# Order of context conversions and PSUM evictions on VectorE in the cross-attention phase

A Trainium2 kernel in raw Bass, reviewed for correctness before it was run.

## The reference

~~~python
import numpy as np
import jax
import jax.numpy as jnp
def _softmax(x, axis=-1):
    return jax.nn.softmax(x, axis=axis)
def _gelu(x):
    return jax.nn.gelu(x, approximate=True)
def _silu(x):
    return jax.nn.silu(x)
def _sigmoid(x):
    return jax.nn.sigmoid(x)
def _layernorm(x, axis=-1, eps=1e-05):
    m = jnp.mean(x, axis=axis, keepdims=True)
    v = jnp.var(x, axis=axis, keepdims=True)
    return (x - m) / jnp.sqrt(v + eps)
def _scatter_add(tgt, idx, src, axis=0):
    return tgt.at[idx].add(src)
def _segment_sum(src, seg, n):
    return jax.ops.segment_sum(src, seg, n)
kernel_name = 'mk_xattn_ffn_d1_seqx_r2_a8d380'
def setup_inputs(seed: int=0):
    np.random.seed(seed)
    _w = jnp.asarray
    def _rec_inputs():
        import jax
        import jax.numpy as jnp
        _rk = jax.random.key(seed)
        x = -0.000125 + 0.9999 * jax.random.normal(jax.random.fold_in(_rk, 1), (2, 1024, 2048), jnp.float32)
        _lenS = 1024 - jax.random.randint(jax.random.fold_in(_rk, 7), (2,), 0, max(1, 1024 // 4) + 1, jnp.int32)
        _lenS2 = 2048 - jax.random.randint(jax.random.fold_in(_rk, 8), (2,), 0, max(1, 2048 // 4) + 1, jnp.int32)
        _ctx_4096P = jax.random.normal(jax.random.fold_in(_rk, 11), (2, 16, 2048), jnp.float32)
        _ctx_4096c = jax.random.dirichlet(jax.random.fold_in(_rk, 511), 0.3 * jnp.ones((16,), jnp.float32), (2, 2048))
        _ctx_4096t = jnp.einsum('bsk,bkd->bsd', _ctx_4096c, _ctx_4096P)
        _ctx_4096t = _ctx_4096t * jax.lax.rsqrt(jnp.mean(jnp.square(_ctx_4096t)) + 1e-12) * 0.953939
        ctx_4096 = -5.72187e-05 + 0.999849 * (_ctx_4096t + 0.3 * jax.random.normal(jax.random.fold_in(_rk, 611), (2, 2048, 2048), jnp.float32))
        return (x, ctx_4096)
    x, ctx_4096 = _rec_inputs()
    def _L0_xattn_setup():
        import jax, jax.numpy as jnp
        import numpy as np
        QMIN = 0.0
        QMAX = 255.0
        def fake_quant(x, scale, zp):
            s = scale.reshape(())
            z = zp.reshape(())
            q = jnp.clip(jnp.round(x / s + z), QMIN, QMAX)
            return (q - z) * s
        key = jax.random.key(seed)
        k1, k2 = jax.random.split(key)
        B, M, K, N = (4, 1024, 2048, 2048)
        x1 = jax.random.normal(k1, (B, M, K), dtype=jnp.float32)
        x2 = jax.random.normal(k2, (B, K, N), dtype=jnp.float32)
        x1_scale = jnp.full((1,), 8.0 / 255.0, dtype=jnp.float32)
        x1_zp = jnp.full((1,), 128.0, dtype=jnp.float32)
        x2_scale = jnp.full((1,), 8.0 / 255.0, dtype=jnp.float32)
        x2_zp = jnp.full((1,), 128.0, dtype=jnp.float32)
        return {'x1': x1, 'x2': x2, 'x1_scale': x1_scale, 'x1_zp': x1_zp, 'x2_scale': x2_scale, 'x2_zp': x2_zp}
    _L0_xattn_all = _L0_xattn_setup()
    _L0_xattn_in = {k: v for k, v in _L0_xattn_all.items() if k in ('x1_scale', 'x1_zp', 'x2_scale', 'x2_zp')}
    del _L0_xattn_all
    def _L0_ffn_setup():
        import jax, jax.numpy as jnp
        import numpy as np
        B, T, D_IN, D_OUT = (8, 1024, 2048, 2048)
        N_LORAS, RANK = (16, 32)
        SCALING = 1.0
        key = jax.random.key(seed)
        ks = jax.random.split(key, 8)
        std = 1.0 / D_IN ** 0.5
        x = jax.random.normal(ks[0], (B, T, D_IN), dtype=jnp.float32)
        idx = jax.random.randint(ks[1], (B,), 0, N_LORAS)
        gate = jax.nn.one_hot(idx, N_LORAS, dtype=jnp.float32)
        kernel = jax.random.normal(ks[2], (D_IN, D_OUT), dtype=jnp.float32) * std
        bias = jnp.zeros((D_OUT,), dtype=jnp.float32)
        lora_A = jax.random.normal(ks[3], (N_LORAS, RANK, D_IN), dtype=jnp.float32) * std
        lora_B = jax.random.normal(ks[4], (N_LORAS, D_OUT, RANK), dtype=jnp.float32) * 0.01
        lora_A_shared = jax.random.normal(ks[5], (RANK, D_IN), dtype=jnp.float32) * std
        lora_B_shared = jax.random.normal(ks[6], (D_OUT, RANK), dtype=jnp.float32) * 0.01
        return {'x': x, 'gate': gate, 'kernel': kernel, 'bias': bias, 'lora_A': lora_A, 'lora_B': lora_B, 'lora_A_shared': lora_A_shared, 'lora_B_shared': lora_B_shared}
    _L0_ffn_all = _L0_ffn_setup()
    _L0_ffn_in = {k: v for k, v in _L0_ffn_all.items() if k in ('gate', 'kernel', 'bias', 'lora_A', 'lora_B', 'lora_A_shared', 'lora_B_shared')}
    del _L0_ffn_all
    return {'x': x, 'ctx_4096': ctx_4096, 'L0_xattn_x1_scale': _L0_xattn_in['x1_scale'], 'L0_xattn_x1_zp': _L0_xattn_in['x1_zp'], 'L0_xattn_x2_scale': _L0_xattn_in['x2_scale'], 'L0_xattn_x2_zp': _L0_xattn_in['x2_zp'], 'L0_ffn_gate': _L0_ffn_in['gate'], 'L0_ffn_kernel': _L0_ffn_in['kernel'], 'L0_ffn_bias': _L0_ffn_in['bias'], 'L0_ffn_lora_A': _L0_ffn_in['lora_A'], 'L0_ffn_lora_B': _L0_ffn_in['lora_B'], 'L0_ffn_lora_A_shared': _L0_ffn_in['lora_A_shared'], 'L0_ffn_lora_B_shared': _L0_ffn_in['lora_B_shared']}
def reference(x, ctx_4096, L0_xattn_x1_scale, L0_xattn_x1_zp, L0_xattn_x2_scale, L0_xattn_x2_zp, L0_ffn_gate, L0_ffn_kernel, L0_ffn_bias, L0_ffn_lora_A, L0_ffn_lora_B, L0_ffn_lora_A_shared, L0_ffn_lora_B_shared):
    import jax
    import jax.numpy as jnp
    def _L0_xattn_ref(x1, x2, x1_scale, x1_zp, x2_scale, x2_zp):
        import jax, jax.numpy as jnp
        import numpy as np
        QMIN = 0.0
        QMAX = 255.0
        def fake_quant(x, scale, zp):
            s = scale.reshape(())
            z = zp.reshape(())
            q = jnp.clip(jnp.round(x / s + z), QMIN, QMAX)
            return (q - z) * s
        q1 = fake_quant(x1, x1_scale, x1_zp)
        q2 = fake_quant(x2, x2_scale, x2_zp)
        return jnp.matmul(q1, q2)
    def _L0_ffn_ref(x, gate, kernel, bias, lora_A, lora_B, lora_A_shared, lora_B_shared):
        import jax, jax.numpy as jnp
        import numpy as np
        B, T, D_IN, D_OUT = (8, 1024, 2048, 2048)
        N_LORAS, RANK = (16, 32)
        SCALING = 1.0
        base_out = jnp.matmul(x, kernel) + bias
        b = gate.shape[0]
        x_flat = x.reshape(b, -1, x.shape[-1])
        A_eff = jnp.einsum('bn,nri->bri', gate, lora_A)
        B_eff = jnp.einsum('bn,nor->bor', gate, lora_B)
        Ax = jnp.einsum('bri,bti->btr', A_eff, x_flat)
        delta_flat = jnp.einsum('bor,btr->bto', B_eff, Ax)
        Ax_s = jnp.einsum('ri,bti->btr', lora_A_shared, x_flat)
        delta_flat = delta_flat + jnp.einsum('or,btr->bto', lora_B_shared, Ax_s)
        delta = delta_flat.reshape(x.shape[:-1] + (kernel.shape[-1],))
        return base_out + (SCALING * delta).astype(base_out.dtype)
    x = x + _L0_xattn_ref(_layernorm(x, axis=-1), ctx_4096, L0_xattn_x1_scale, L0_xattn_x1_zp, L0_xattn_x2_scale, L0_xattn_x2_zp)
    x = x + _L0_ffn_ref(_layernorm(x, axis=-1), L0_ffn_gate, L0_ffn_kernel, L0_ffn_bias, L0_ffn_lora_A, L0_ffn_lora_B, L0_ffn_lora_A_shared, L0_ffn_lora_B_shared)
    return x
_drawn_inputs = setup_inputs
def setup_inputs(seed=0):
    import zlib
    import numpy as np
    out = dict(_drawn_inputs(seed))
    spreads = {'L0_ffn_bias': (0.0, 2.0)}
    factors = {'L0_ffn_gate': 8.0,
     'L0_ffn_lora_A': 8.0,
     'L0_ffn_lora_B': 8.0,
     'L0_ffn_lora_A_shared': 29.247,
     'L0_ffn_lora_B_shared': 29.643,
     'L0_ffn_kernel': 8.0}
    for name, (base, spread) in spreads.items():
        noise = np.random.default_rng([zlib.crc32(name.encode()), seed]).standard_normal(out[name].shape)
        drawn = base * np.exp(spread * noise) if base else spread * noise
        out[name] = jnp.asarray(drawn.astype(out[name].dtype))
    for name, factor in factors.items():
        out[name] = (out[name] * factor).astype(out[name].dtype)
    return out
~~~

## The kernel before

This version passed the check below.

Parts that the change does not touch are left out, as marked.

~~~python
from contextlib import ExitStack
import concourse.bass as bass
from concourse import mybir
F32 = mybir.dt.float32
F16 = mybir.dt.float16
BF16 = mybir.dt.bfloat16
I32 = mybir.dt.int32
ALU = mybir.AluOpType
ACT = mybir.ActivationFunctionType
AX = mybir.AxisListType
RED = bass.bass_isa.ReduceOp
P = 128
ROUND = 1.5 * 2.0 ** 23
CENTRE = 127.0
ONES = 2.0 ** 5
COL_SCALE = 2.0 ** -16
EPS = 1e-5
Y_SCALE = 2.0 ** 9
A_TOP = 2.0 ** 3
P_SCALE = 2.0 ** -9
W_TOP = 2.0 ** 13
TINY = 2.0 ** -40
EXPONENT = 0x7F800000
def build(nc, x, ctx_in, par, w, bias, lora_a, lora_b, lora_as, lora_bs, out):
    NBATCH, TOK, D = x.shape
    KT = D // P
    TILES = TOK // P
    NW = 512
    NBLK = D // NW
    NG = 4
    GU = KT // NG
    NGATE = par.shape[1] - 4
    RANK = lora_bs.shape[0]
    NQ = lora_a.shape[2]
    GPB = NGATE // NBATCH
    GT = TOK // GPB
    TPG = GT // P
    RQ = RANK // NQ
    GQ = RQ * NGATE
    R2 = 2 * RANK
    ag_scratch = nc.dram_tensor("ag_scratch", (P, NGATE, KT, RANK), F32, kind="Internal").ap()
    a_scratch = nc.dram_tensor("a_scratch", (NGATE, P, KT, 2 * R2), F16, kind="Internal").ap()
    q_scratch = nc.dram_tensor("q_scratch", (TILES, P, D), BF16, kind="Internal").ap()
    bg_scratch = nc.dram_tensor("bg_scratch", (RANK, NGATE, D), F32, kind="Internal").ap()
# ... lines 45 to 50 left out
    with ExitStack() as es:
        def sb(name, shape, dt):
            return es.enter_context(nc.sbuf_tensor(name, shape, dt))
        def sem(name):
            return es.enter_context(nc.semaphore(name))
# ... lines 56 to 68 left out
        psum = es.enter_context(nc.psum_tensor("psum", [P, 8, NW], F32))
# ... lines 70 to 82 left out
        KC = KT // NBLK
# ... lines 84 to 116 left out
        RC = sc[:, 30:38]
        RSUM0 = 38
        RSUM = sc[:, RSUM0:RSUM0 + TILES]
        MV = sc[:, 46:48]
        WMX = sc[:, 48:48 + NG]
# ... lines 122 to 124 left out
        BMX = sc[:, 60:60 + NBLK + 1]
# ... lines 126 to 128 left out
        AMX = sc[:, 112:112 + 4]
# ... lines 130 to 205 left out
        X_USES = NBLK * NG - 2
        PER_B = X_USES + NBLK * (NG + 2)
        MAXED = 2
        def first_use(b, maxed):
            return b * (PER_B + maxed * (NBLK - 1))
        def place1(b, j, g, maxed):
            return first_use(b, maxed) + (g if isinstance(j, int) and j == 0 else j * NG + (g - 2))
        def place2(b, j, m, maxed):
            own = 0 if b else maxed
# ... lines 215 to 243 left out
        CB = TILES - 1
        ax_bank = [TILES - 1, TILES - 2, 0, 1]
        LNB = 3
        LNL = LNB * (NBLK - 2)
        TURNS = TILES // 2 + TILES
        saved_by = [LNB - LNB // 2, LNB // 2]
        SAVED = [(NBLK - 2) * n + (TILES - LNL) // 2 for n in saved_by]
# ... lines 251 to 254 left out
        BLOCK_IN = MAXED // 2 + NG // 2 + 4
        block = es.enter_context(nc.Block())
        @block.sync
        def _(sp):
# ... lines 259 to 359 left out
            def w_block(b, j, gs=range(NG)):
                for g in gs:
                    load_w(b, j, g, lambda jj: grp_w(b, jj, g))
                    if g == 1 and isinstance(j, int) and j == 0:
                        turn_y(b, 0)
                        turn_y(b, 1)
# ... lines 366 to 524 left out
        def _(act):
# ... lines 526 to 556 left out
            def split_hi(b, t):
                act.wait_ge(normed2, b * TILES + t + 1)
                act.wait_ge(turned[0], turns2(b, t - 1, 0) if t else turns1(b, TILES - 2))
                if b == 0 and t == 0:
                    act.wait_ge(bg_dram[0], 16 * (NBLK // 2))
                act.activation(hl[:, 0, :], xn[:, :], ACT.Copy).then_inc(y_hi, 1)
# ... lines 563 to 593 left out
            def freed(b, j, g):
                if isinstance(j, int) and j == 0:
                    return x_freed(b, NBLK - 2, g)
                if g < NG - 1:
# ... lines 598 to 602 left out
            def w_groups(b, j, gs):
                for g in gs:
                    if isinstance(j, int) and j == 0:
                        act.wait_ge(summed, (b + 1) * NBLK - 2)
                    if b == 0:
# ... lines 608 to 644 left out
            def b_eff_out(n):
                c = n // 2
                act.wait_ge(be_full, n + 1)
                if n == 0:
                    act.wait_ge(turned[0], turns1(0, TILES - 2))
                    act.wait_ge(turned[1], turns1(0, TILES - 1))
                if c >= 2 and n % 2 == 0:
                    act.wait_ge(bg_dram[c % 2], 16)
                    act.wait_ge(peaks, c)
# ... lines 654 to 679 left out
            for b in range(NBATCH):
                def column(j):
                    n = b * NBLK + j
                    act.wait_ge(csum_full, n + 1)
                    if b and j < 2:
                        act.wait_ge(biased, b * NBLK * TILES)
                    act.activation(col_parts[:, n % 2, :], psum[:, CB, :], ACT.Copy, scale=D1).then_inc(col_hi, 1)
# ... lines 687 to 767 left out
        def _(pe):
            def bank_free(k, t):
                if not (isinstance(k, int) and k == 0):
                    pe.wait_ge(evicted, (k - 1) * TILES + t + 1)
            def group1(j, t, g):
                for u in range(GU):
                    k = g * GU + u
                    last = pe.matmul(psum[:, t, :], lhs_q[:, k, t * P:(t + 1) * P], ring_q[:, g, j % 2, u, :],
                                     start=(k == 0), stop=False)
                if g < NG - 1 and t == TILES - 1:
                    last.then_inc(ring_free, 1)
            def ring_ready(b, j, g):
                if j == 0 and g >= 2:
                    pe.wait_ge(head_conv, 2 * b + g - 1)
                else:
                    pe.wait_ge(converted, grp1(b, j, g) + 1)
            def column_sum(b, j):
# ... lines 785 to 791 left out
                else:
                    pe.wait_ge(pats, 5)
                    pe.wait_ge(pa_dve, 2 * KC)
                    for g in range(NG):
                        for u in range(GU):
                            last = pe.matmul(psum[:, CB, :], ones_b[:, :], ring_q[:, g, 0, u, :],
                                             start=(g == 0 and u == 0), stop=(g == NG - 1 and u == GU - 1))
                    last.then_inc(csum_full, 1)
            def column_term(b, j, tiles):
# ... lines 801 to 804 left out
            def tile_start(b, j, t):
                if j == 0:
                    pe.wait_ge(turned[t % 2], turns1(b, t))
                bank_free(blk(b, 0, j), t)
                if b == 0 and j == 1:
                    pe.wait_ge(pa_act if t < 4 else be_out, KC + t + 1 if t < 4 else t + 1)
            def a_effective(c):
# ... lines 812 to 905 left out
            def lora_in(b, g):
# ... lines 907 to 910 left out
                for kk in range(KT):
                    for h in range(2):
                        last = pe.matmul(psum[:, bank, 0:GT], a_st[:, kk, :], lhs[:, h, kk, g * GT:(g + 1) * GT],
                                         start=(kk == 0 and h == 0), stop=(kk == KT - 1 and h == 1))
                last.then_inc(ax_done, 1)
            for b in range(NBATCH):
# ... lines 917 to 964 left out
                        if t >= 2:
                            delta(t - 2)
                    delta(TILES - 4)
                    delta(TILES - 3)
                    last_bases(j + blk(b, 1, 0))
                    delta(TILES - 2)
                    delta(TILES - 1)
        @block.vector
        def _(dve):
            steps = [0]
            def then(ins, lap=None):
                steps[0] += 1
                ins.then_inc(chain, 1)
                dve.wait_ge(chain, steps[0] if lap is None else lap + steps[0])
            dve.wait_ge(par_in, 16)
            then(dve.memset(ROUND_BACK, -(ROUND + CENTRE)))
            then(dve.reciprocal(IS1, S1))
            then(dve.reciprocal(IS2, S2))
            then(dve.tensor_tensor(S12, S1, S2, ALU.mult))
            then(dve.tensor_scalar(T0, Z1, -1.0, CENTRE, ALU.mult, ALU.add))
            then(dve.tensor_scalar(T1, Z2, -1.0, CENTRE, ALU.mult, ALU.add))
            then(dve.tensor_scalar(D1, T0, COL_SCALE, None, ALU.mult))
            then(dve.tensor_tensor(D2S, T1, S12, ALU.mult))
            dve.tensor_scalar(KD, T0, D2S, float(D), ALU.mult, ALU.mult).then_inc(consts, 1)
            dve.wait_ge(consts, 1)
            def lora_pattern():
                dve.wait_ge(pats, 3)
                then(dve.tensor_reduce(eye, ident.rearrange("p (n r) -> p r n", r=RQ), AX.X, ALU.add))
                dve.tensor_tensor(gmat.rearrange("p (r g) -> p r g", g=NGATE),
                                  eye.unsqueeze(2).to_broadcast([P, RQ, NGATE]),
                                  gate_p.unsqueeze(1).to_broadcast([P, RQ, NGATE]), ALU.mult).then_inc(gmat_in, 1)
            def a_eff_out(k):
                c = k // KC
                dve.wait_ge(pa_full, k + 1)
                dve.tensor_copy(a_part[c % 2].rearrange("p (g k r) -> p g k r", g=NGATE, k=KC)[:, :, k % KC, :].rearrange(
                                    "p g (q r) -> p q r g", q=NQ),
                                psum[:, 4 + k % KC, 0:NQ * GQ].rearrange("p (q r g) -> p q r g", q=NQ, g=NGATE)).then_inc(pa_dve, 1)
            def statistics(tiles, lap=None, first=0):
                for c, part in list(enumerate(tiles))[first:]:
                    last = dve.bn_stats(stats[:, 0, c, :], part)
                then(last, lap)
                if lap is not None:
                    dve.sem_inc(go_dve, 1)
                then(dve.bn_aggr(MV, stats[:, 0, :, :]), lap)
                dve.tensor_scalar(VEPS, MV[:, 1:2], EPS, None, ALU.add).then_inc(var_ready, 1)
            def inverse_root(m, factor, lap=None):
                dve.wait_ge(rooted, m + 1)
                then(dve.reciprocal(RSTD, ROOT), lap)
                then(dve.tensor_scalar(T0, RSTD, RSTD, VEPS, ALU.mult, ALU.mult), lap)
                then(dve.tensor_scalar(T0, T0, -0.5, 1.5, ALU.mult, ALU.add), lap)
                then(dve.tensor_scalar(RSTD, RSTD, T0, factor, ALU.mult, ALU.mult), lap)
            def norm_next(b, t, lap=None):
                dve.wait_ge(x_in[0], t * 16 + 16 * (1 + 1))
                statistics([xn[:, c * NW:(c + 1) * NW] for c in range(NBLK)], lap)
                inverse_root(t + norm_no(b, 0, 0), 1.0, lap)
                dve.tensor_scalar(xn[:, :], xn[:, :], MV[:, 0:1], RSTD, ALU.subtract, ALU.mult).then_inc(normed, 1)
                dve.wait_ge(relued, t + TILES * b + 1)
                dve.tensor_scalar(xn[:, :], xn[:, :], 255.0, ROUND, ALU.min, ALU.add).then_inc(rounded, 1)
            def stats1(t):
                dve.wait_ge(x_in[t], 16)
                for c in range(NBLK):
                    last = dve.bn_stats(stats[:, t % 2, c, :], x2[:, t, c * NW:(c + 1) * NW])
                then(last)
            def norm_pair(p):
                for i in range(2):
                    then(dve.bn_aggr(MV2[:, i, :], stats[:, i, :, :]))
                dve.tensor_scalar(VEPS2, MV2[:, :, 1], EPS, None, ALU.add).then_inc(var_ready, 1)
                dve.wait_ge(var_ready, p + 1)
                dve.wait_ge(rooted, p + 1)
                then(dve.reciprocal(RSTD2, ROOT2))
                then(dve.tensor_tensor(T2, RSTD2, RSTD2, ALU.mult))
                then(dve.tensor_tensor(T2, T2, VEPS2, ALU.mult))
                then(dve.tensor_scalar(T2, T2, -0.5, 1.5, ALU.mult, ALU.add))
                then(dve.tensor_tensor(RSTD2, RSTD2, T2, ALU.mult))
                scale, shift = pair_cols(SCALE1, p), pair_cols(SHIFT1, p)
                then(dve.tensor_scalar(scale, RSTD2, IS1, None, ALU.mult))
                then(dve.tensor_tensor(T2, MV2[:, :, 0], scale, ALU.mult))
                dve.tensor_scalar(shift, T2, -1.0, Z1, ALU.mult, ALU.add).then_inc(normed, 1)
                dve.wait_ge(normed, p + 1)
            def round1(t):
                dve.wait_ge(relued, t + 1)
                dve.tensor_scalar(q_buf(t), q_buf(t), 255.0, ROUND, ALU.min, ALU.add).then_inc(rounded, 1)
            def row_terms(b):
                dve.wait_ge(q_rows, (b + 1) * TILES)
                dve.tensor_scalar(RC, RSUM, D2S, KD, ALU.mult, ALU.add).then_inc(rows_ready, 1)
            def column_low(b, j):
                n = b * NBLK + j
                v = col_parts[P // 2:P, n % 2, :]
                dve.wait_ge(col_hi, n + 1)
                dve.scalar_tensor_tensor(out=v, in0=psum[P // 2:P, CB, :], scalar=D1[P // 2:P, :], in1=v,
                                         op0=ALU.mult, op1=ALU.subtract).then_inc(col_ready, 1)
            def freed(b, j, g):
                if j >= 2:
                    return x_freed(b, j - 2, g)
                if g < NG - 1:
                    return ring_free, ring_uses(b - 1, 1, NBLK - 1) + g + 1
                return base_done, TILES * blk2(b, 0)
            def ctx_group(b, j, g):
                i = grp1(b, j, g)
                s = stage[:, i % 2, :, :]
                dve.wait_ge(act_conv, act1(b, j, g) + 1)
                dve.tensor_scalar(s, s, 255.0, ROUND, ALU.min, ALU.add).then_inc(dve_mid, 1)
                if b or j >= 2:
                    dve.wait_ge(*freed(b, j, g))
                dve.wait_ge(dve_mid, b * X_USES + (g if j == 0 else j * NG + g - 2) + 1)
                dve.tensor_scalar(ring_q[:, g, j % 2, :, :], s, -(ROUND + CENTRE), None, ALU.add).then_inc(converted, 1)
                if j:
                    add_group(b, j, g)
            def head_group_mid(b, g):
                dve.wait_ge(head_act, 2 * b + g - 1)
                v = head_buf(b, g)
                dve.tensor_scalar(v, v, 255.0, ROUND, ALU.min, ALU.add).then_inc(head_mid, 1)
            def head_group_end(b, g):
                if b:
                    dve.wait_ge(*freed(b, 0, g))
                dve.wait_ge(head_mid, 2 * b + g - 1)
                dve.tensor_scalar(ring_q[:, g, 0, :, :].rearrange("p (h u) n -> p h (u n)", h=2), head_buf(b, g),
                                  -(ROUND + CENTRE), None, ALU.add).then_inc(head_conv, 1)
            def add_group(b, j, g):
                n = b * NBLK + j
                m = n - 1
                if g:
                    if j == 0:
                        dve.wait_ge(head_conv, 2 * b + max(g - 1, 1))
                    if j or g == 1:
                        dve.wait_ge(converted, grp1(b, j, g) + 1)
                    if g > 1:
                        dve.wait_ge(grouped, m * (NG - 1) + g - 1)
                    dve.tensor_tensor(qsum4, ring_q[:, 0, j % 2, :, :] if g == 1 else qsum4, ring_q[:, g, j % 2, :, :],
                                      ALU.add).then_inc(grouped, 1)
                if g == NG - 1:
                    dve.wait_ge(grouped, (m + 1) * (NG - 1))
                    dve.tensor_tensor(qsum[:, 0:2 * NW], qsum[:, 0:2 * NW], qsum[:, 2 * NW:4 * NW],
                                      ALU.add).then_inc(folded, 1)
                    dve.wait_ge(folded, m + 1)
                    dve.tensor_tensor(qfold[:, n % 2, :], qsum[:, 0:NW], qsum[:, NW:2 * NW], ALU.add).then_inc(summed, 1)
            def w_group(b, j, g):
                dve.wait_ge(act_conv, act_w(b, j, g) + 1)
                if isinstance(j, int) and j == 0:
                    dve.wait_ge(*x_freed(b, NBLK - 1, g))
                dve.scalar_tensor_tensor(out=ring[:, g, 1, :, :], in0=stage[:, half_w(b, g), :, :], scalar=of_block(CW0, j),
                                         in1=ring[:, g, 0, :, :], op0=ALU.mult, op1=ALU.subtract).then_inc(converted, 1)
            def b_pair(b, j, h):
                dve.wait_ge(act_conv, act_b(b, j, h) + 1)
                v = b_st[R2:P, 2 * h:2 * h + 2, :]
                dve.scalar_tensor_tensor(out=v, in0=stage[R2:P, half_b(b, j, h), 0:2, :], scalar=of_block(CB0, j)[R2:P, :],
                                         in1=v, op0=ALU.mult, op1=ALU.subtract).then_inc(converted, 1)
            def evict1(b, j, t):
                dve.wait_ge(psum_full, blk(b, 0, j) * TILES + t + 1)
                dve.wait_ge(with_row, (2 + j) * TILES + t + 1 if b else min(j, 1) * TILES + t + 1)
                v = x2[:, t, j * NW:(j + 1) * NW]
                dve.scalar_tensor_tensor(out=v, in0=psum[:, t, :], scalar=S12, in1=v,
                                         op0=ALU.mult, op1=ALU.add).then_inc(evicted, 1)
            def early_stats2(b, t):
                for c in range(NBLK - 1):
                    dve.bn_stats(stats[:, t % 2, c, :], x2[:, t, c * NW:(c + 1) * NW])
            def late_stats2(b, t, first=NBLK - 1):
                dve.wait_ge(evicted, blk(b, 0, NBLK - 1) * TILES + t + 1)
                for c in range(first, NBLK):
                    last = dve.bn_stats(stats[:, t % 2, c, :], x2[:, t, c * NW:(c + 1) * NW])
                then(last)
                then(dve.bn_aggr(MV, stats[:, t % 2, :, :]))
                dve.tensor_scalar(VEPS, MV[:, 1:2], EPS, None, ALU.add).then_inc(var_ready, 1)
            def stats2(b, t):
                late_stats2(b, t, 0)
            def norm2(b, t):
                inverse_root(norm_no(b, 1, t), Y_SCALE)
                dve.tensor_scalar(xn[:, :], x2[:, t, :], MV[:, 0:1], RSTD, ALU.subtract, ALU.mult).then_inc(normed2, 1)
            def low2(b, t):
                n = b * TILES + t
                dve.wait_ge(y_hi, n + 1)
                if n == 0:
                    dve.wait_ge(bg_dram[1], 16 * (NBLK // 2))
                dve.wait_ge(turned[1], turns2(b, t - 1, 1) if t else turns1(b, TILES - 1))
                dve.tensor_tensor(hl[:, 1, :], xn[:, :], hl[:, 0, :], ALU.subtract).then_inc(y_lo, 1)
            def evict2(b, j, t):
                cols = bass.ds(j * NW, NW)
                dve.wait_ge(psum_full, (blk(b, 1, 0) + j) * TILES + t + 1)
                dve.wait_ge(biased, (blk2(b, 0) + j) * TILES + t + 1)
                v = x2[:, t, cols]
                dve.scalar_tensor_tensor(out=v, in0=psum[:, t, :], scalar=of_block(INVS0, j), in1=v,
                                         op0=ALU.mult, op1=ALU.add).then_inc(evicted, 1)
            def product_p(b, g):
                n = b * GPB + g
                bank = ax_bank[g]
                dve.wait_ge(ax_done, n + 1)
                then(dve.tensor_copy(p_part[:, g, :], psum[R2:P, bank, 0:GT]))
                for h in range(2):
                    last = dve.tensor_tensor(psum[h * R2:(h + 1) * R2, bank, GT:2 * GT], psum[0:R2, bank, 0:GT],
                                             p_part[:, g, :], ALU.add)
                last.then_inc(p_sum, 1)
                dve.wait_ge(p_sum, n + 1)
                dve.wait_ge(p_hi, n + 1)
                dve.scalar_tensor_tensor(out=p_st[:, g, 1, :], in0=psum[:, bank, GT:2 * GT],
                                         scalar=P_SCALE, in1=p_st[:, g, 0, :],
                                         op0=ALU.mult, op1=ALU.subtract).then_inc(p_ready, 1)
            def power_of_two(dst, src):
                then(dve.tensor_scalar(T0, src, TINY, None, ALU.max))
                then(dve.tensor_scalar(dst.bitcast(I32), T0.bitcast(I32), EXPONENT, None, ALU.bitwise_and))
            def evict_and_convert(b, j):
                if j == 0:
                    row_terms(b)
                ctx_group(b, j + 1, 0)
                column_low(b, j)
                ctx_group(b, j + 1, 1)
                for t in range(4):
                    evict1(b, j, t)
                if j == 1:
                    shared_low(b)
                    gate_low(b, 0)
                    gate_low(b, 1)
                ctx_group(b, j + 1, 2)
                for t in range(4, 6):
                    evict1(b, j, t)
                ctx_group(b, j + 1, 3)
                if j == 1:
                    gate_low(b, 2)
                    gate_low(b, 3)
                for t in range(6, TILES):
                    evict1(b, j, t)
            def peak_a(c):
                dve.wait_ge(pa_dve if c < 2 else pa_act, (c % 2 + 1) * KC)
                dve.tensor_reduce(AMX[:, c:c + 1], a_part[c % 2], AX.X, ALU.max, apply_absolute_value=True).then_inc(a_peaks, 1)
            def peaks_a():
                dve.wait_ge(sh_in, 16)
                then(dve.tensor_reduce(MX_A, ash(0), AX.XY, ALU.max, apply_absolute_value=True))
                dve.wait_ge(a_peaks, NBLK)
                then(dve.tensor_reduce(T0, AMX, AX.X, ALU.max))
                dve.tensor_tensor(MX_A, MX_A, T0, ALU.max).then_inc(red_in, 1)
            def peak_b(c):
                dve.wait_ge(be_out, 2 * (c + 1))
                dve.tensor_reduce(BMX[:, c:c + 1], b_part[c % 2], AX.X, ALU.max,
                                  apply_absolute_value=True).then_inc(peaks, 1)
            def peaks_b():
                for c in range(NBLK):
                    peak_b(c)
                dve.wait_ge(sh_in, 32)
                dve.tensor_reduce(BMX[:, NBLK:NBLK + 1], bsh, AX.X, ALU.max, apply_absolute_value=True).then_inc(peaks, 1)
                dve.wait_ge(peaks, NBLK + 1)
                dve.tensor_reduce(MX_B, BMX, AX.X, ALU.max).then_inc(red_in, 1)
            def power_a():
                dve.wait_ge(red_out, 1)
                power_of_two(PW_A, PW_A)
                then(dve.reciprocal(SA, PW_A))
                then(dve.tensor_scalar(SA, SA, A_TOP, None, ALU.mult))
                dve.reciprocal(ISA, SA).then_inc(a_scale, 1)
            def shared_low(b):
                dve.wait_ge(a_hi, b * (GPB + 1) + 1)
                for n in range(2):
                    last = dve.scalar_tensor_tensor(out=a_f16[:, n, :, R2 + RANK:2 * R2], in0=ash(b), scalar=SA,
                                                    in1=a_f16[:, n, :, RANK:R2], op0=ALU.mult, op1=ALU.subtract)
                last.then_inc(a_lo, 1)
            def gate_low(b, g):
                dve.wait_ge(a_hi, b * (GPB + 1) + g + 2)
                dve.scalar_tensor_tensor(out=a_f16[:, g % 2, :, R2:R2 + RANK], in0=a_gates[:, g, :, :],
                                         scalar=SA, in1=a_f16[:, g % 2, :, 0:RANK],
                                         op0=ALU.mult, op1=ALU.subtract).then_inc(a_lo, 1)
            def power_b():
                dve.wait_ge(red_out, 2)
                dve.wait_ge(a_scale, 1)
                power_of_two(PW_B, PW_B)
                then(dve.reciprocal(PW_B, PW_B))
                then(dve.tensor_scalar(PW_B, PW_B, SA, W_TOP, ALU.mult, ALU.mult))
            def max_of_w(j, n):
                g = NG - MAXED + n if n < MAXED else n - MAXED
                place = (lambda jj: grp_max(jj, n)) if n < MAXED else (lambda jj: grp_w(0, jj, g))
                h = place(0) % 2
                before = X_USES // 2 + (0 if n < MAXED else 1)
                dve.wait_ge(stage_in[h], j * (16 * BLOCK_IN) + 16 * before)
                if not isinstance(j, int):
                    dve.sem_inc(go_dve, 1)
                ins = dve.tensor_reduce(WMX[:, n:n + 1], stage[:, h, :, :].rearrange("p u n -> p (u n)"), AX.X, ALU.max,
                                        apply_absolute_value=True)
                ins.then_inc(converted if n < MAXED else w_peaks, 1)
            def max_of_first_w(g):
                dve.wait_ge(w_in[g % 2], 16 * (g // 2 + 1))
                dve.tensor_reduce(WMX[:, g:g + 1], w_first(g), AX.X, ALU.max, apply_absolute_value=True).then_inc(w_peaks, 1)
            def all_of_w(j):
                if isinstance(j, int) and j == 0:
                    dve.wait_ge(w_peaks, NG)
                else:
                    dve.wait_ge(converted, grp_max(j, MAXED - 1) + 1)
                    dve.wait_ge(w_peaks, j * (NG - MAXED) + NG)
                if not isinstance(j, int):
                    dve.sem_inc(go_dve, 1)
                dve.tensor_reduce(MX_W, WMX, AX.X, ALU.max).then_inc(red_in, 1)
            SCALE_STEPS = 7
            def product_scale(j, lap=None):
                dve.wait_ge(red_out, j + 3)
                if lap is not None:
                    dve.sem_inc(go_dve, 1)
                then(dve.tensor_scalar(T0, PW_W, TINY, None, ALU.max), lap)
                then(dve.tensor_scalar(PW_W.bitcast(I32), T0.bitcast(I32), EXPONENT, None, ALU.bitwise_and), lap)
                then(dve.reciprocal(PW_W, PW_W), lap)
                then(dve.tensor_scalar(PW_W, PW_W, Y_SCALE * W_TOP, None, ALU.mult), lap)
                then(dve.tensor_tensor(SS, PW_B, PW_W, ALU.min), lap)
                then(dve.tensor_scalar(of_block(CW0, j), SS, 1.0 / Y_SCALE, None, ALU.mult), lap)
                then(dve.tensor_tensor(of_block(CB0, j), SS, ISA, ALU.mult), lap)
                dve.reciprocal(of_block(INVS0, j), SS).then_inc(scales, 1)
                dve.wait_ge(scales, j + 1)
            stats1(0)
            stats1(1)
            lora_pattern()
            norm_pair(0)
            stats1(2)
            round1(0)
            round1(1)
            stats1(3)
            norm_pair(1)
            for k in range(KC):
                a_eff_out(k)
            ctx_group(0, 0, 0)
            round1(2)
            round1(3)
            ctx_group(0, 0, 1)
            stats1(4)
            head_group_mid(0, 2)
            head_group_end(0, 2)
            stats1(5)
            norm_pair(2)
            head_group_mid(0, 3)
            head_group_end(0, 3)
            for k in range(KC, 2 * KC):
                a_eff_out(k)
            round1(4)
            round1(5)
            peak_a(0)
            peak_a(1)
            stats1(6)
            stats1(7)
            norm_pair(3)
            round1(6)
            round1(7)
            LAP = 6 * LNB + SCALE_STEPS
            for b in range(NBATCH):
                for j in range(NBLK - 1):
                    evict_and_convert(b, j)
                    if b == 0 and j == 0:
                        peak_a(2)
                        peak_a(3)
                        peaks_a()
                        power_a()
                        peaks_b()
                    if b == 0 and j == 1:
                        max_of_first_w(0)
                    if b == 0 and j == 2:
                        for g in range(1, NG):
                            max_of_first_w(g)
                        all_of_w(0)
                        power_b()
                j = NBLK - 1
                early_stats2(b, 0)
                column_low(b, j)
                evict1(b, j, 0)
                late_stats2(b, 0)
                if b == 0:
                    product_scale(0)
                early_stats2(b, 1)
                norm2(b, 0)
                evict1(b, j, 1)
                late_stats2(b, 1)
                low2(b, 0)
                evict1(b, j, 2)
                norm2(b, 1)
                evict1(b, j, 3)
                early_stats2(b, 2)
                late_stats2(b, 2)
                low2(b, 1)
                evict1(b, j, 4)
                evict1(b, j, 5)
                w_group(b, 0, 0)
                w_group(b, 0, 1)
                evict1(b, j, 6)
                evict1(b, j, 7)
                w_group(b, 0, 2)
                w_group(b, 0, 3)
                for t in range(2, TILES):
                    if t == 4:
                        product_p(b, 0)
                        for h in range(2):
                            b_pair(b, 0, h)
                    if b == 0 and t == 6:
                        max_of_w(1, 0)
                        max_of_w(1, 1)
                    norm2(b, t)
                    if t + 1 < TILES:
                        stats2(b, t + 1)
                    low2(b, t)
                evict2(b, 0, 0)
                product_p(b, 1)
                if b == 0:
                    max_of_w(1, 2)
                evict2(b, 0, 1)
                if b == 0:
                    max_of_w(1, 3)
                    all_of_w(1)
                evict2(b, 0, 2)
                if b == 0:
                    product_scale(1)
                product_p(b, 2)
                for g in range(2):
                    w_group(b, 1, g)
                evict2(b, 0, 3)
                product_p(b, 3)
                for g in range(2, NG):
                    w_group(b, 1, g)
                for t in range(4, TILES):
                    evict2(b, 0, t)
                for h in range(2):
                    b_pair(b, 1, h)
                with dve.Fori(1, NBLK - 1) as j:
                    if b + 1 < NBATCH:
                        lap = (j - 1) * LAP
                        norm_next(b + 1, LNB * (j - 1), lap)
                        max_of_w(j + 1, 0)
                        max_of_w(j + 1, 1)
                        norm_next(b + 1, LNB * (j - 1) + 1, lap)
                        max_of_w(j + 1, 2)
                        max_of_w(j + 1, 3)
# ... lines 1384 to 1395 left out
                if b + 1 < NBATCH:
# ... lines 1397 to 1405 left out
                    for g in range(2):
                        ctx_group(b + 1, 0, g)
                    evict2(b, NBLK - 1, 5)
                    for g in range(2, NG):
# ... lines 1410 to 1417 left out
_INS = (("x", "x"), ("ctx_in", "ctx_4096"),
# ... lines 1419 to 1421 left out
def kernel(**inputs):
# ... lines 1423 to 1434 left out
    for short, name in _INS:
        if short == "par":
            small = [_np.asarray(inputs[n]).reshape(1) for n in name]
            a = _np.concatenate([_np.tile(_np.concatenate(small), (128, 1)),
# ... lines 1439 to 1443 left out
        args[short] = nc.dram_tensor(f"in_{short}", a.shape, _mybir.dt.from_np(a.dtype), kind="ExternalInput").ap()
    shape = tuple(arrays["in_x"].shape)
    args["out"] = nc.dram_tensor("out", shape, _mybir.dt.float32, kind="ExternalOutput").ap()
# ... lines 1447 to 1449 left out
~~~

## The change

The change lets VectorE finish all four context groups of block `j + 1` before it evicts the PSUM tiles of block `j`. The next block's operands and column sum are then ready as early as possible, and TensorE does not wait on late groups. For the first block of the first batch, four evictions stay ahead of the later groups, because PSUM banks 0 to 3 are needed there by the low-rank setup. The arithmetic and the number of semaphore increments are unchanged.

~~~diff
--- before.py
+++ after.py
@@ -1161,27 +1161,26 @@
             def power_of_two(dst, src):
                 then(dve.tensor_scalar(T0, src, TINY, None, ALU.max))
                 then(dve.tensor_scalar(dst.bitcast(I32), T0.bitcast(I32), EXPONENT, None, ALU.bitwise_and))
             def evict_and_convert(b, j):
+                last_first = 4 if b == 0 and j == 0 else 0
                 if j == 0:
                     row_terms(b)
                 ctx_group(b, j + 1, 0)
                 column_low(b, j)
                 ctx_group(b, j + 1, 1)
-                for t in range(4):
+                for t in range(last_first):
                     evict1(b, j, t)
                 if j == 1:
                     shared_low(b)
                     gate_low(b, 0)
                     gate_low(b, 1)
-                ctx_group(b, j + 1, 2)
-                for t in range(4, 6):
-                    evict1(b, j, t)
-                ctx_group(b, j + 1, 3)
+                for g in range(2, NG):
+                    ctx_group(b, j + 1, g)
                 if j == 1:
                     gate_low(b, 2)
                     gate_low(b, 3)
-                for t in range(6, TILES):
+                for t in range(last_first, TILES):
                     evict1(b, j, t)
             def peak_a(c):
                 dve.wait_ge(pa_dve if c < 2 else pa_act, (c % 2 + 1) * KC)
                 dve.tensor_reduce(AMX[:, c:c + 1], a_part[c % 2], AX.X, ALU.max, apply_absolute_value=True).then_inc(a_peaks, 1)
~~~

## The check

The check is the build for the chip, then a run in the instruction-level simulator with its race detector on. The run must end, and the outputs must be finite and agree with the reference within bounds. The ways it can end:

A. it passes
B. a data race: two accesses to the same memory (SBUF, PSUM or DRAM) that nothing orders, a PSUM bank conflict among them
C. a semaphore race: a wait that different increments can meet, or an increment or clear that is not ordered with a wait and can change what the wait sees
D. deadlock or hang: instructions wait on each other for ever, whether the build finds the cycle, the simulator stops, or the run times out
E. NaN or inf turns up in an output or on the way
F. wrong values: finite, but they differ from the reference by more than the check allows
G. a read of memory that was never written or still holds another tile's data, or an access out of bounds
H. the build refuses the kernel: no space, an operand or instruction that the hardware rules do not allow, or a check of the builder such as low-precision accumulation
I. the chip stops the program with an error

## The review, before the run

**Counts.** Every `evict1`, `ctx_group`, `shared_low` and `gate_low` still runs as often as before. `evicted`, `converted`, `dve_mid`, `grouped`, `folded`, `summed` and `a_lo` therefore keep their totals. The relative order within each semaphore is also unchanged: groups go 0 to 3 and tiles 0 to 7. No threshold shifts.

**Ring reuse.** `ctx_group(b, j+1, g)` overwrites slot `(j+1) % 2`, last read by block `j-1`, behind `dve.wait_ge(*freed(b, j, g))`. All `evict1(b, j-1, t)` calls ran in the previous call, after `psum_full` for that block. Block `j` evictions are not needed to free the slot. For b = 1 and block 1, the wait is on batch 0's second phase. Safe.

**PSUM banks.** TensorE reuses bank t only after `pe.wait_ge(evicted, (k - 1) * TILES + t + 1)`. Later evictions delay it but do not expose a bank. The column sum in bank 7 was already followed by evictions 6 and 7 in the old order. `column_low` does not move relative to context groups 0 and 1.

**Deadlock.** A cycle needs ScalarE to wait on a block `j` eviction before it converts group 2 or 3 of block `j+1`. The candidate is b = 0, j = 0, where effective-A and effective-B products borrow banks. Evictions 0 to 3 stay first there, but 4 and 5 now follow group 3. If ScalarE placed `b_eff_out(0)` before that conversion, the engines would lock. ScalarE's order is not shown, so some risk remains. `b_eff_out(4)` must come after the conversion in both versions, because it waits on `peaks`, which is produced after the whole call.

**Low-rank residuals at j = 1.** `shared_low` and `gate_low` wait on `a_hi` and touch `a_f16`, with no visible tie to evictions.

**`x2` on VectorE itself.** This is the place that deserves the least trust. After the j = 2 call the code runs `early_stats2(b, 0)`, whose `bn_stats` reads `x2[:, 0, c * NW:(c + 1) * NW]` for c = 0, 1, 2 with no wait. Slice c = 2 is columns 1024 to 1535, written by `evict1(b, 2, 0)`. The order must come from some earlier wait on VectorE's own progress.

- Old order: evictions 0 to 3 came before `ctx_group(b, 3, 2)`. That call waits on `dve_mid`, incremented by a VectorE instruction later than `evict1(b, 2, 0)`. The waits on `converted`, `grouped` and `folded` follow. The write was therefore known to be complete.
- New order, b = 0: evictions come last, but `all_of_w(0)` and `power_b()` follow. `power_b()` contains `then(...)` waits on `chain`, so the write is covered.
- New order, b = 1: the `if b == 0 and j == 2` body is skipped. The sequence is eight `evict1(1, 2, t)` calls and then `early_stats2(1, 0)`. The only waits between are `psum_full` for tiles 1 to 7 of the same block and `with_row`. TensorE's bank wait for that block covers evictions of block 1, not `evict1(1, 2, 0)`. Nothing visible ties `with_row` to that eviction.
- The first covering wait is `evicted` inside `late_stats2(1, 0)`, after the read.

The kernel guards same-engine dependences everywhere else: `then`, `dve.wait_ge(dve_mid, ...)`, and `late_stats2` waiting on `evicted`. The VectorE page of the Trainium skill says the pipeline drain does not by itself make a same-engine read after write safe. Seven evictions lie between, so the values may well come out right in time order. A detector that demands a semaphore still has an unordered write and read of `x2` tile 0.

Slices 0 and 1 are covered by later context groups. `early_stats2(b, 1)` and `early_stats2(b, 2)` come after the `evicted` wait in `late_stats2(b, 0)`.

**Numerics, shapes, initialisation.** No operand, dtype or view changes.

Chances: A 14%, B 72%, C 2%, D 9%, E 0.5%, F 1%, G 0.5%, H 0.5%, I 0.5%.

Forecast: B

## The result

The version failed with a data race.

~~~text
RaceCondition: Single-core race (core 0)
READ(x2) without proper synchronization with prior op WRITE(x2) which is DVE instruction #610, but this READ is only synchronized with DVE instructions through #608.
Prior Instruction I-6630 : DVE TensorScalarPtr wait:S[with_row]>=33 out=[dt.float32@x2_set+1024:[[16384, 128], [1, 512]]] in=[dt.float32@psum_set:[[4096, 128], [1, 512]], dt.float32@sc_set+6:[[116, 128], [1, 1]], dt.float32@x2_set+1024:[[16384, 128], [1, 512]]] op0=AluOpType.mult reverse0=False op1=AluOpType.add reverse1=False apply_transpose=False is_tensor_scalar_addr=False is_scalar_tensor_tensor=True is_tensor_tensor_scan=False negate_second_output=False  update:S[evicted]++1
Current Instruction I-6654 : DVE BNStats out=[dt.float32@stats_set+12:[[48, 128], [1, 6]]] in=[dt.float32@x2_set+1024:[[16384, 128], [1, 512]]] 
~~~

## The repair

A later version passed the same check. Against the failing version:

~~~diff
--- before.py
+++ after.py
@@ -1110,18 +1110,19 @@
                 dve.scalar_tensor_tensor(out=v, in0=stage[R2:P, half_b(b, j, h), 0:2, :], scalar=of_block(CB0, j)[R2:P, :],
                                          in1=v, op0=ALU.mult, op1=ALU.subtract).then_inc(converted, 1)
             def evict1(b, j, t):
                 dve.wait_ge(psum_full, blk(b, 0, j) * TILES + t + 1)
                 dve.wait_ge(with_row, (2 + j) * TILES + t + 1 if b else min(j, 1) * TILES + t + 1)
                 v = x2[:, t, j * NW:(j + 1) * NW]
                 dve.scalar_tensor_tensor(out=v, in0=psum[:, t, :], scalar=S12, in1=v,
                                          op0=ALU.mult, op1=ALU.add).then_inc(evicted, 1)
             def early_stats2(b, t):
+                dve.wait_ge(evicted, blk(b, 0, NBLK - 2) * TILES + t + 1)
                 for c in range(NBLK - 1):
                     dve.bn_stats(stats[:, t % 2, c, :], x2[:, t, c * NW:(c + 1) * NW])
             def late_stats2(b, t, first=NBLK - 1):
                 dve.wait_ge(evicted, blk(b, 0, NBLK - 1) * TILES + t + 1)
                 for c in range(first, NBLK):
                     last = dve.bn_stats(stats[:, t % 2, c, :], x2[:, t, c * NW:(c + 1) * NW])
                 then(last)
                 then(dve.bn_aggr(MV, stats[:, t % 2, :, :]))
                 dve.tensor_scalar(VEPS, MV[:, 1:2], EPS, None, ALU.add).then_inc(var_ready, 1)
~~~

## Why

**Which trip.** `D` is 2048 and `TOK` is 1024, so `NBLK` is 4 and `TILES` is 8. The prior write waits for `S[with_row]>=33` and updates `evicted`, so it is an `evict1`. For b = 0 its threshold `min(j, 1) * TILES + t + 1` never exceeds 16. For b = 1, `(2 + j) * TILES + t + 1` equals 33 at j = 2, t = 0. Its output starts at element 1024 of `x2`, which is tile 0, column 2 × 512. The write is `evict1(1, 2, 0)`.

The reader is a `BNStats` from the same `x2+1024` into `stats_set+12`, which is `stats[:, 0, 2, :]` at six values per slice. It is the c = 2 step of `early_stats2(1, 0)`.

**Old order.** The loop `for t in range(4): evict1(b, j, t)` stood before `ctx_group(b, j + 1, 2)`. That group waits on `dve_mid`, which a VectorE instruction behind those four evictions increments. More waits on VectorE's own semaphores follow in groups 2 and 3. The write to tile 0 was therefore known complete when `early_stats2(b, 0)` ran, although `early_stats2` has no wait of its own.

**New order.** `last_first` is 4 only for b = 0, j = 0, so at j = 2 all evictions come after group 3.
- For b = 0 the block under `if b == 0 and j == 2` still follows. Its `all_of_w(0)` waits on `w_peaks`, which VectorE raises after the evictions, and `power_b()` has `then(...)` waits.
- For b = 1 that block is skipped. Between the write and the read stand only the waits of the remaining evictions, on `psum_full` and `with_row`, and the tool credits neither with covering the write.

The message says the read is ordered only through VectorE instruction #608, while the write is #610. That fits the code. The last wait on VectorE's own work is `dve.wait_ge(folded, m + 1)`. Behind the instruction it waits for come the `qfold` addition and then `evict1(1, 2, 0)`. Reading these three as #608, #609 and #610 assumes consecutive numbering.

Slices c = 0 and c = 1 were written in earlier calls, and later context groups wait past those writes.

**Repair.** One line does it all: `dve.wait_ge(evicted, blk(b, 0, NBLK - 2) * TILES + t + 1)` at the head of `early_stats2`. In the lines printed, only `evict1` and `evict2` on VectorE raise `evicted`, one at a time in program order. The threshold is the count reached when `evict1(b, 2, t)` completes. The wait is met by the writing instruction's own increment, so it is a real ordering and a cure.

Of the calls printed, only `early_stats2(1, 0)` needs it. The calls for tiles 1 and 2 stand behind `late_stats2(b, 0)`, whose `evicted` threshold is already higher. For b = 0 the waits named above cover tile 0.

The repair leaves the order in `evict_and_convert` as the change made it, and the check passes. The new order is thus acceptable to the check once the reader has its wait, and the late evictions of tiles 4 and 5 at b = 0, j = 0 cause no deadlock.

**Not settled.** The message names one race only. That the repaired version passes shows that no other remains that the checker finds.

## On a chip

Harm is unlikely, though nothing was run on a chip. The Trainium skill's VectorE page reports stale same-engine reads between two consecutive operations without a semaphore, and says that one intervening VectorE operation removes them. Here seven evictions and two `bn_stats` stand between, so by that measurement the values would come out right, but no semaphore guarantees it.

## The review in hindsight

The forecast was right, and so was the place. The deciding step was to follow the `x2` slice into the caller and to treat the two batches apart: "New order, b = 1: the `if b == 0 and j == 2` body is skipped." That left eight evictions followed directly by `early_stats2(1, 0)`, with no wait on VectorE's own progress. The tool named exactly that write and that read. The review also explained why the old order passed, through the `dve_mid` wait in `ctx_group(b, 3, 2)`.

One detail is loose: "The first covering wait is `evicted` inside `late_stats2(1, 0)`". Before it, `evict1(1, 3, 0)` waits on `psum_full`, and `bank_free` makes TensorE wait for `evicted` of the previous block in that bank. If the block's matmuls go through `tile_start`, that wait covers the write earlier. It still comes after the read, so the conclusion stands.

## What to carry to other kernels

When instructions on one engine are reordered, look for later readers that had no wait of their own and were ordered only because some unrelated wait happened to stand between writer and reader. Follow the last moved write past the end of the changed function into the caller, separately for each branch of conditions such as `if b == 0`, since one trip may keep a covering wait that another lacks. Place the wait at the reader, on the semaphore that the writing instruction increments, and check that its threshold cannot be met without that increment.
